# A change to a kernel

A Trainium2 kernel in Tile. Each change is traced through the code before it is run; then its result is given, and at the end why.

## The inputs

The reference program's inputs, by name, type and shape:

~~~text
L0_attn_x: float32 [4, 1024, 128]
L0_attn_W_in: float32 [128, 512]
L0_attn_conv_w: float32 [256, 4]
L0_attn_conv_b: float32 [256]
L0_attn_W_xproj: float32 [256, 40]
L0_attn_W_dt: float32 [8, 256]
L0_attn_b_dt: float32 [256]
L0_attn_A_log: float32 [256, 16]
L0_attn_D: float32 [256]
L0_attn_W_out: float32 [256, 128]
L0_ffn_wg: float32 [128, 8]
L0_ffn_w1: float32 [8, 128, 512]
L0_ffn_b1: float32 [8, 512]
L0_ffn_w2: float32 [8, 512, 128]
L0_ffn_b2: float32 [8, 128]
L1_attn_Wq: float32 [128, 128]
L1_attn_Wk: float32 [128, 128]
L1_attn_Wv: float32 [128, 128]
L1_attn_Wo: float32 [128, 128]
L1_attn_Wf1: float32 [128, 8]
L1_attn_Wf2: float32 [8, 128]
L1_attn_Wg1: float32 [128, 8]
L1_attn_Wg2: float32 [8, 128]
L1_attn_norm_weight: float32 [128]
L1_ffn_phi_w: float32 [2048, 128]
L1_ffn_phi_b: float32 [2048]
L1_ffn_expert_w: float32 [64, 128, 128]
L1_ffn_expert_b: float32 [64, 128]
~~~

## The kernel

This version passes the check below. Parts that the changes do not touch are left out, as marked.

~~~python
from contextlib import ExitStack
from types import SimpleNamespace
import concourse.bass as bass
import concourse.tile as tile
from concourse import mybir
from concourse._compat import with_exitstack
from concourse.masks import make_identity, make_upper_triangular
F32 = mybir.dt.float32
I32 = mybir.dt.int32
BF16 = mybir.dt.bfloat16
AF = mybir.ActivationFunctionType
ALU = mybir.AluOpType
AX = mybir.AxisListType
PSUM = bass.MemoryType.PSUM
DRAM = bass.MemoryType.DRAM
P = 128
B, S, D = 4, 1024, 128
T = B * S
NT = T // P
EPS = 1e-5
E, K, H, CAP = 8, 2, 512, 1024
NHC = H // P
NSLOT = E * CAP
NSB = NSLOT // P
DI, DS, DC, DR = 256, 16, 4, 8
NC = DI // P
XO = (0, 32, 64)
POOL_STATES = frozenset(n for n in range(DS) if n * 6 % DS >= 6)
NE, PS = 64, 32
NS = NE * PS
NSC = NS // P
NH, HD = 16, 8
GO = 32
ENGINES = {
    mybir.EngineType.PE, mybir.EngineType.DVE, mybir.EngineType.Activation,
    mybir.EngineType.Pool,
}
COLS = {}
# ... lines 39 to 49 left out
NCOLS = _n
@with_exitstack
def macaron_kernel(ctx: ExitStack, tc: tile.TileContext, a: dict, out: bass.AP):
    nc = tc.nc
    const = ctx.enter_context(tc.tile_pool(name="const", bufs=1))
    small = ctx.enter_context(tc.tile_pool(name="small", bufs=2))
    dram = ctx.enter_context(tc.tile_pool(name="dram", bufs=1, space=DRAM))
    x = const.tile([P, NT, D], F32, name="x")
    x_in = a["x"].rearrange("b (j p) d -> p (b j) d", p=P)
    for j in range(0, NT, 4):
        nc.sync.dma_start(out=x[:, j : j + 4, :], in_=x_in[:, j : j + 4, :])
    def load(name, shape, pool=const, eng=nc.scalar):
        t = pool.tile(shape, F32, name=name, tag=name)
        eng.dma_start(out=t, in_=a[name])
        return t
    cols = load("cols", [P, NCOLS])
    wg = load("wg", [D, E])
    ident = const.tile([P, P], F32, name="ident")
    make_identity(nc, ident)
    eps_t = const.tile([P, 1], F32, name="eps_t")
    nc.gpsimd.memset(eps_t, EPS)
    half_t = const.tile([P, 1], F32, name="half_t")
    nc.gpsimd.memset(half_t, -0.5)
    y2_d = dram.tile([K * T + NSLOT, D], F32, name="y2_d")
    zero = const.tile([P, 512], F32, name="zero")
    nc.gpsimd.memset(zero, 0.0)
    nc.sync.dma_start(
        out=y2_d[: K * T, :].rearrange("(p r) d -> p (r d)", p=P).rearrange(
            "p (r c) -> p r c", c=512
        ),
        in_=zero.unsqueeze(1).to_broadcast([P, K * T * D // P // 512, 512]),
    )
    def ln_begin(tag):
        return (
            const.tile([P, NT, 2], F32, name=f"mv{tag}"),
            const.tile([P, NT], F32, name=f"rstd{tag}"),
            const.tile([P, NT], F32, name=f"nmr{tag}"),
        )
    def ln_sums(ln, j0, n=4):
        for j in range(j0, j0 + n):
            st = small.tile([P, 6], F32, name="st", bufs=4)
            nc.vector.bn_stats(st, x[:, j, :])
            nc.vector.bn_aggr(ln[0][:, j, :], st)
    def ln_eps(ln, j0, n=4):
        nc.vector.tensor_scalar(
            ln[1][:, j0 : j0 + n], ln[0][:, j0 : j0 + n, 1], EPS, None, ALU.add
        )
    def ln_stats(ln, j0, n=4):
        ln_sums(ln, j0, n)
        ln_eps(ln, j0, n)
    def ln_pow(ln, j0, n=4):
        js = slice(j0, j0 + n)
        nc.gpsimd.tensor_tensor(
            ln[1][:, js], ln[1][:, js], half_t.to_broadcast([P, n]), ALU.pow
        )
    def ln_minus(ln, j0, n=4):
        mv, rstd, nmr = ln
        js = slice(j0, j0 + n)
        nc.vector.scalar_tensor_tensor(
            nmr[:, js], mv[:, js, 0], -1.0, rstd[:, js], ALU.mult, ALU.mult
        )
    def ln_root(ln, j0, n=4):
        ln_pow(ln, j0, n)
        ln_minus(ln, j0, n)
    def ln_group(ln, j0):
        ln_stats(ln, j0)
        ln_root(ln, j0)
    def ln_stats_act(ln, j0, n=4):
        mv, rstd, nmr = ln
        js = slice(j0, j0 + n)
        junk = small.tile([P, D], F32, name="junk")
# ... lines 121 to 130 left out
    def ln_root_pool(ln, j0, n=4):
        _, rstd, nmr = ln
        js = slice(j0, j0 + n)
        nc.gpsimd.tensor_tensor(
            rstd[:, js], rstd[:, js], half_t.to_broadcast([P, n]), ALU.pow
        )
        nc.gpsimd.tensor_tensor(nmr[:, js], nmr[:, js], rstd[:, js], ALU.mult)
# ... lines 138 to 151 left out
    def ln_apply(dst, j, ln):
        _, rstd, nmr = ln
        nc.scalar.activation(
            dst, x[:, j, :], AF.Identity, bias=nmr[:, j : j + 1], scale=rstd[:, j : j + 1]
        )
    def moe_routes(tag, tp):
        xn_d = dram.tile([T, D], F32, name=f"xn_d{tag}")
        def iota(name, shape, pattern, base=0, mult=0, dtype=F32):
            t = tp.tile(shape, dtype, name=name)
            nc.gpsimd.iota(
                t, pattern, base=base, channel_multiplier=mult,
                allow_small_or_imprecise_dtypes=True,
            )
            return t
        tri_f = tp.tile([P, P], F32, name="tri_f")
        make_upper_triangular(nc, tri_f, val=1.0, diag=False)
        tri = tp.tile([P, P], BF16, name="tri")
        nc.gpsimd.tensor_copy(tri, tri_f)
        ones = tp.tile([P, P], BF16, name="ones")
# ... lines 171 to 175 left out
        keep = tp.tile([P, E, K * NT], F32, name="keep")
        nc.gpsimd.memset(keep, 1.0)
        nc.gpsimd.memset(keep[:, :, 0:1], 0.0)
        mask = tp.tile([P, E, 1 + K * NT], BF16, name="mask")
# ... lines 180 to 183 left out
        m = tp.tile([P, K, NT], F32, name="m")
        t1 = tp.tile([P, NT], F32, name="t1")
        end = tp.tile([P, K, NT], F32, name="end")
        sc = tp.tile([P, NT, E], F32, name="sc")
        eq = tp.tile([P, NT, E], F32, name="eq")
        xn_v = xn_d.rearrange("(j p) d -> p j d", p=P)
        lgs = tp.tile([P, NT, E], F32, name="lgs")
        def tiles(j, ln, eng, xp, ps, tag=None):
            xn = xp.tile([P, 4, D], F32, name="xr")
            for i in range(4):
                ln_apply(xn[:, i, :], j + i, ln)
            yield
            pt = ps.tile([P, 4, P], F32, name="pt", tag=tag or "pt")
            for i in range(4):
                nc.tensor.transpose(pt[:, i, :], xn[:, i, :], ident)
            yield
            eng.dma_start(out=xn_v[:, j : j + 4, :], in_=xn)
            xT = xp.tile([P, 4, P], F32, name="xrT")
            nc.scalar.copy(xT, pt)
            yield
            lg = ps.tile([P, 4, E], F32, name="lg", tag=tag or "lg")
            for i in range(4):
                nc.tensor.matmul(lg[:, i, :], xT[:, i, :], wg, start=True, stop=True)
            yield
            nc.scalar.copy(lgs[:, j : j + 4, :], lg)
            yield
        def top_two(j0, w):
            js = slice(j0, j0 + w)
            lg = lgs[:, js, :]
            bc = [P, w, E]
            rev_b = rev.unsqueeze(1).to_broadcast(bc)
            s_, q_ = lg, eq[:, js, :]
            for k in range(K):
                o = 1 + k * NT + js.start
                mk = mask[:, :, o : o + w].rearrange("p e j -> p j e")
                nc.vector.tensor_reduce(m[:, k, js], s_, AX.X, ALU.max)
                nc.vector.tensor_tensor(
                    q_, s_, m[:, k, js].unsqueeze(2).to_broadcast(bc), ALU.is_equal
                )
                nc.vector.tensor_tensor(q_, q_, rev_b, ALU.mult)
                nc.vector.tensor_reduce(t1[:, js], q_, AX.X, ALU.max)
                t1_b = t1[:, js].unsqueeze(2).to_broadcast(bc)
                nc.vector.tensor_tensor(mk, rev_b, t1_b, ALU.is_equal)
                if k + 1 < K:
                    nc.vector.scalar_tensor_tensor(
                        sc[:, js, :], mk, -1e30, s_, ALU.mult, ALU.add
                    )
                    s_ = sc[:, js, :]
                nc.vector.tensor_scalar(
                    end[:, k, js], t1[:, js], -float(CAP), float((E + 1) * CAP),
                    ALU.mult, ALU.add,
                )
        def slots(src, dest, gate):
            with ExitStack() as s1:
                sp = s1.enter_context(tc.tile_pool(name=f"rslot{tag}", bufs=1))
                wk = s1.enter_context(tc.tile_pool(name=f"rwork{tag}", bufs=4))
                ps1 = s1.enter_context(tc.tile_pool(name=f"rps1{tag}", bufs=1, space=PSUM))
                colp = ps1.tile([P, P], F32, name="colp")
                nc.scalar.copy(colp, col)
                C = K * NT
                tot = ps1.tile([P, E * C], F32, name="tot")
                nc.tensor.matmul(tot, ones, mask[:, :, 0:C], start=True, stop=True)
                pre = ps1.tile([P, E * C], F32, name="pre")
                nc.tensor.matmul(pre, tri, mask[:, :, 1:], start=True, stop=True)
                pos = sp.tile([P, E * C], F32, name="pos")
# ... lines 249 to 254 left out
                slot = sp.tile([P, C], F32, name="slot")
# ... lines 256 to 259 left out
                full = sp.tile([P, C], F32, name="full")
                nc.vector.tensor_tensor(full, slot, end_f, ALU.is_ge)
                slot_i = sp.tile([P, C], I32, name="slot_i")
# ... lines 263 to 265 left out
                hl_i = sp.tile([P, 2, C], I32, name="hl_i")
                nc.vector.tensor_scalar(hl_i[:, 0, :], slot_i, P - 1, None, ALU.bitwise_and)
                nc.vector.tensor_scalar(hl_i[:, 1, :], slot_i, 7, None, ALU.logical_shift_right)
                hl = sp.tile([P, 2, C], BF16, name="hl")
                nc.vector.tensor_copy(hl, hl_i)
                inv = ps1.tile([P, 2, NSB], F32, name="inv")
                W = 8
                for c0 in range(0, C, W):
                    cs = slice(c0, c0 + W)
                    lo = wk.tile([P, W, P], BF16, name="lo")
# ... lines 276 to 280 left out
                    hi = wk.tile(hb, BF16, name="hi")
# ... lines 282 to 285 left out
                    hv = wk.tile([P, W, 2, NSB], BF16, name="hv")
# ... lines 287 to 295 left out
                none = sp.tile([P, NSB], F32, name="none")
                nc.vector.tensor_scalar(none, inv[:, 1, :], 0.0, None, ALU.is_equal)
                nc.vector.tensor_tensor(none, none, spare, ALU.mult)
                row = sp.tile([P, NSB], F32, name="row")
# ... lines 300 to 305 left out
                d = sp.tile([P, NT], F32, name="d")
                nc.gpsimd.tensor_tensor(d, m[:, 1, :], m[:, 0, :], ALU.subtract)
                nc.scalar.activation(d, d, AF.Exp)
                g1 = sp.tile([P, NT], F32, name="g1")
# ... lines 310 to 316 left out
    def moe_experts(w1, w2, b2, tag, xn_d, src, dest):
        with ExitStack() as s1:
            gp = s1.enter_context(tc.tile_pool(name=f"gath{tag}", bufs=20))
            wk = s1.enter_context(tc.tile_pool(name=f"ework{tag}", bufs=3))
            ps = s1.enter_context(tc.tile_pool(name=f"eps{tag}", bufs=2, space=PSUM))
            psh = s1.enter_context(tc.tile_pool(name=f"epsh{tag}", bufs=4, space=PSUM))
            NBLK = NSB // 4
            gs, dTs, hTs, eos = {}, {}, {}, {}
            spacer = wk.tile([P, 1], F32, name="spacer")
            def gather(c):
                gs[c] = gp.tile([P, D], F32, name="g")
                nc.gpsimd.indirect_dma_start(
                    out=gs[c], out_offset=None, in_=xn_d,
                    in_offset=bass.IndirectOffsetOnAxis(ap=src[:, c : c + 1], axis=0),
                )
            def scatter(c):
                d = nc.gpsimd.indirect_dma_start(
                    out=y2_d,
                    out_offset=bass.IndirectOffsetOnAxis(ap=dest[:, c : c + 1], axis=0),
                    in_=eos[c // 4][:, c % 4, :], in_offset=None,
                )
                tc.declare_no_dep(d.ins, group=f"rows{tag}", reason="rows of their own")
                tc.add_to_no_dep_group(f"rows{tag}", d.ins)
            def turn(blk):
                pt = ps.tile([P, 4, P], F32, name="pt")
                for i in range(4):
                    nc.tensor.transpose(pt[:, i, :], gs.pop(blk * 4 + i), ident)
                dTs[blk] = wk.tile([P, 4 * P], F32, name="dT")
                nc.vector.tensor_copy(dTs[blk], pt.rearrange("p i q -> p (i q)"))
            def hidden(blk):
                e = blk * 4 * P // CAP
                dT = dTs.pop(blk)
                hT = hTs[blk] = wk.tile([P, NHC, 4 * P], F32, name="hT")
                for hc in range(NHC):
                    ph = psh.tile([P, 4 * P], F32, name="ph")
# ... lines 352 to 358 left out
            def output(blk):
                e = blk * 4 * P // CAP
                hT = hTs.pop(blk)
                po = ps.tile([P, 4, D], F32, name="po")
# ... lines 363 to 368 left out
                eos[blk] = wk.tile([P, 4, D], F32, name="eo", bufs=4)
# ... lines 370 to 372 left out
            AHEAD = 4
# ... lines 374 to 394 left out
    def combine(gate, ln, n=2, tag=None):
        y_v = y2_d[: K * T, :].rearrange("(k j p) d -> p k j d", k=K, p=P)
        ys = {}
        def bring(j, yp):
            if j < NT:
                y = ys[j] = yp.tile([P, K, 4, D], F32, name="y", tag=tag or "y")
                for k in range(K):
                    nc.sync.dma_start(out=y[:, k, :, :], in_=y_v[:, k, j : j + 4, :])
        def second(j, i):
            nc.vector.scalar_tensor_tensor(
                ys[j][:, 1, i, :], ys[j][:, 1, i, :], gate[:, 1, j + i : j + i + 1],
                x[:, j + i, :], ALU.mult, ALU.add,
            )
# ... lines 408 to 436 left out
        return bring, pieces
    def run(pieces):
        for _ in pieces:
            pass
    def mamba_layer(ln, ln_next, first, route, rxp):
        HB = 512
        NJ = HB // P
        bc_d = dram.tile([B, 2, 2, DS, HB], F32, name="bc_d")
        with ExitStack() as s:
            wp = s.enter_context(tc.tile_pool(name="mw", bufs=1))
            xp = s.enter_context(tc.tile_pool(name="mx", bufs=2))
            bp = s.enter_context(tc.tile_pool(name="mb", bufs=2))
            tp = s.enter_context(tc.tile_pool(name="mtmp", bufs=2))
            wk = s.enter_context(tc.tile_pool(name="mwork", bufs=4))
            ps = s.enter_context(tc.tile_pool(name="mps", bufs=1, space=PSUM))
            psb = s.enter_context(tc.tile_pool(name="mpsb", bufs=1, space=PSUM))
            psa = s.enter_context(tc.tile_pool(name="mpsa", bufs=4, space=PSUM))
            psy = s.enter_context(tc.tile_pool(name="mpsy", bufs=1, space=PSUM))
# ... lines 455 to 458 left out
            cw = wp.tile([P, DC, DI], F32, name="cw")
# ... lines 460 to 464 left out
            def col(name, c):
                i = COLS[name].start + c
                return cols[:, i : i + 1]
            A = wp.tile([P, NC * DS], F32, name="A")
            nc.scalar.activation(A, cols[:, COLS["A_log"]], AF.Exp)
            nc.vector.tensor_scalar(A, A, -1.0, None, ALU.mult)
            dg = wp.tile([P, NC, P], F32, name="dg")
            for c in range(NC):
                nc.vector.tensor_scalar(dg[:, c, :], ident, col("D", c), None, ALU.mult)
            xTs = [wp.tile([P, DC - 1 + S], F32, name=f"xT{i}") for i in range(2)]
            for t in xTs:
                nc.gpsimd.memset(t[:, 0 : DC - 1], 0.0)
            def prologue(b, h, r, ps=ps, tag="mm"):
# ... lines 478 to 481 left out
                for i in range(NJ):
                    g = b * (S // P) + h * NJ + i
                    xn = wk.tile([P, D], F32, name="xn")
# ... lines 485 to 488 left out
                pt = ps.tile([P, NJ, P], F32, name="pt", tag=tag)
# ... lines 490 to 494 left out
                zs = bp.tile([P, NC, HB], F32, name="zs", bufs=3)
                uc = bp.tile([P, NC, HB], F32, name="uc")
                pu = None
                for q in range(2 * NC + 1):
# ... lines 499 to 506 left out
                    if q < 2 * NC:
                        pu = ps.tile([P, HB], F32, name="pu", tag=tag)
# ... lines 509 to 524 left out
                dbc = r["dbc"] = bp.tile([XO[2] + DS, HB], F32, name="dbc")
                pp = ps.tile([P, HB], F32, name="pp", tag=tag)
# ... lines 527 to 538 left out
                delta = bp.tile([P, HB, NC], F32, name="delta")
                du = bp.tile([P, HB, NC], F32, name="du")
                e = tp.tile([P, HB, NC], F32, name="e")
                pd = None
                for c in range(NC + 1):
# ... lines 544 to 550 left out
                    if c < NC:
                        pd = ps.tile([P, HB], F32, name="pd", tag=tag)
# ... lines 553 to 558 left out
                w = tp.tile([P, HB, NC], F32, name="w")
                nc.scalar.activation(w, e, AF.Identity, bias=one_t)
                yield
                l = tp.tile([P, HB, NC], F32, name="l")
# ... lines 563 to 573 left out
            one_t = wp.tile([P, 1], F32, name="one_t")
            nc.gpsimd.memset(one_t, 1.0)
            NG = 4
            carry = {}
            def fetch(r, n):
                b, h = r["b"], r["h"]
                if n % NG == 0:
                    r["C", n // NG] = wk.tile([P, NG, HB], F32, name="Cs", bufs=3)
# ... lines 582 to 585 left out
                if n in POOL_STATES:
                    r["B", n] = wk.tile([P, HB], F32, name="Bs")
# ... lines 588 to 590 left out
                else:
                    r["B", n] = psb.tile([P, HB], F32, name="pb")
# ... lines 593 to 598 left out
            def feed(r, n):
                eng = nc.gpsimd if n in POOL_STATES else nc.vector
                dBu = r["dBu", n] = wk.tile([P, HB, NC], F32, name="dBu")
                eng.tensor_tensor(
                    dBu, r["du"], r.pop(("B", n)).unsqueeze(2).to_broadcast([P, HB, NC]),
                    ALU.mult,
                )
            def decay(r, n):
                for c in range(NC):
                    dA = r["dA", n, c] = psa.tile([P, HB], F32, name="dA")
                    nc.scalar.activation(
                        dA, r["delta"][:, :, c], AF.Exp,
                        scale=A[:, c * DS + n : c * DS + n + 1],
                    )
            def scan(r, n):
                b, h = r["b"], r["h"]
                dBu = r.pop(("dBu", n))
                hst = r["h", n] = wk.tile([P, HB, NC], F32, name="hst")
                for c in range(NC):
                    nc.vector.tensor_tensor_scan(
                        hst[:, :, c], r.pop(("dA", n, c)), dBu[:, :, c],
                        0.0 if h == 0 else carry[b][:, c, n : n + 1],
                        ALU.mult, ALU.add,
                    )
            def keep(r, n):
                b = r["b"]
                if r["h"] == 0:
                    if n == 0:
                        carry[b] = xp.tile([P, NC, DS], F32, name="carry")
                    nc.scalar.copy(carry[b][:, :, n], r["h", n][:, HB - 1, :])
            def times_c(r, n):
                hc = r["hc", n] = wk.tile([P, HB, NC], F32, name="hc", bufs=3)
                Cs = r["C", n // NG][:, n % NG, :]
                nc.gpsimd.tensor_tensor(
                    hc, r.pop(("h", n)), Cs.unsqueeze(2).to_broadcast([P, HB, NC]), ALU.mult
                )
            def sums(r, n):
                if n == 0:
                    r["py"] = psy.tile([P, NC, HB], F32, name="py")
# ... lines 638 to 647 left out
            def epilogue(r):
                zs = r["zs"]
                nc.vector.tensor_tensor(zs, zs, r["py"], ALU.mult)
                yield
                yield
                po = ps.tile([P, NJ, D], F32, name="po", tag="mm")
# ... lines 654 to 674 left out
            def at(f, k):
                if 0 <= k < len(units):
                    f(rs[units[k][0]], units[k][1])
            with tc.manual_schedule(engines=ENGINES):
# ... lines 679 to 693 left out
                LEAD = 5
# ... lines 695 to 717 left out
    MAX_B = 8.0
    MAX_N2 = 2.0
    def soft_weights(pool):
        phiN = load("phiT", [D, NS], pool)
        pbc = pool.tile([P, NSC], F32, name="pbc")
        flag = pool.tile([1, 1], I32, name="flag")
        with (
            tc.tile_pool(name="fold", bufs=2) as wk,
            tc.tile_pool(name="foldp", bufs=2, space=PSUM) as ps,
        ):
            pb = wk.tile([NSC, P], F32, name="pb", bufs=1)
            nc.scalar.dma_start(out=pb, in_=a["phib"].rearrange("(c p) -> c p", p=P))
            ones = wk.tile([P, P], F32, name="ones", bufs=1)
            nc.gpsimd.memset(ones, 1.0)
            n2 = wk.tile([P, NS // 512], F32, name="n2", bufs=1)
            for q in range(NS // 512):
                qs = slice(q * 512, (q + 1) * 512)
                sq = wk.tile([P, 512], F32, name="sq")
                nc.scalar.activation(sq, phiN[:, qs], AF.Square)
                pn = ps.tile([P, 512], F32, name="pn")
                nc.tensor.matmul(pn, ones, sq, start=True, stop=True)
                nc.vector.tensor_reduce(n2[:, q : q + 1], pn, AX.X, ALU.max)
                pr = ps.tile([P, 512], F32, name="pr")
# ... lines 741 to 745 left out
            pt = ps.tile([P, 512], F32, name="pt", tag="pn")
            nc.tensor.transpose(pt[:, :NSC], pb, ident[:NSC, :NSC])
            nc.scalar.copy(pbc, pt[:, :NSC])
            ab = wk.tile([P, 1], F32, name="ab", bufs=1)
# ... lines 750 to 753 left out
            pc = ps.tile([P, 512], F32, name="pc", tag="pr")
            nc.tensor.matmul(pc[:, 0:1], ones, ab, start=True, stop=True)
            nm = wk.tile([P, 1], F32, name="nm", bufs=1)
# ... lines 757 to 761 left out
            pb_d = dram.tile([1, NS], F32, name="pb_d")
# ... lines 763 to 765 left out
    def expert_weights(pool):
        ew = load("ew", [D, NE, D], pool)
        eb = pool.tile([P, NSC, D], F32, name="eb")
        for g in range(4):
            nc.scalar.dma_start(
                out=eb[g * PS : (g + 1) * PS, :, :].rearrange("p c d -> p (c d)"),
                in_=a["eb"][g].partition_broadcast(PS),
            )
        return ew, eb
    def group_sum(pool):
        smod = pool.tile([P, 4, PS], F32, name="smod")
        sm0 = pool.tile([P, PS], F32, name="sm0")
        nc.vector.tensor_reduce(
            sm0, ident.rearrange("p (g s) -> p s g", s=PS), AX.X, ALU.add
        )
        nc.vector.tensor_copy(smod, sm0.unsqueeze(1).to_broadcast([P, 4, PS]))
        return smod
    def soft_bounded(phiN, phiM, pbc, ew, eb, tag, ln, first=None, rest=None, after=None, last=False, yp=None):
        TB = 512
        HS = NS // 2
        NG = HS // PS
        NK = 2 * NT
        NQ = NS // 512
        CS = NSC // 2
        NB = T // TB
        out_v = out.rearrange("b (j p) d -> p (b j) d", p=P)
        with ExitStack() as s:
            sp = s.enter_context(tc.tile_pool(name=f"soft{tag}", bufs=1))
            xnp = s.enter_context(tc.tile_pool(name=f"sxn{tag}", bufs=3))
            ep = s.enter_context(tc.tile_pool(name=f"sep{tag}", bufs=3))
            dp = s.enter_context(tc.tile_pool(name=f"sdp{tag}", bufs=4))
            lp = s.enter_context(tc.tile_pool(name=f"slp{tag}", bufs=14))
            wk = s.enter_context(tc.tile_pool(name=f"swk{tag}", bufs=4))
            psl = s.enter_context(tc.tile_pool(name=f"spl{tag}", bufs=2, space=PSUM))
            psm = s.enter_context(tc.tile_pool(name=f"spm{tag}", bufs=4, space=PSUM))
            xT = sp.tile([P, T], F32, name="xT")
            nc.gpsimd.memset(xT[96:P, :], 1.0)
            yt = sp.tile([P, NSC, D], F32, name="yt")
            nmh = sp.tile([P, NT, 2], F32, name="nmh")
            nm = sp.tile([P, NT], F32, name="nm")
            nm_d = dram.tile([1, T], F32, name=f"nm_d{tag}")
            smod = group_sum(sp)
            xns, pts, ls, exs, sms, dms, px = {}, {}, {}, {}, {}, {}, {}
            def norm(j):
                g, i = divmod(j, 4)
                if i == 0:
                    xns[g] = xnp.tile([P, 4, D], F32, name="xn")
                ln_apply(xns[g][:, i, :], j, ln)
            def turn(g):
                pts[g] = psl.tile([P, HS], F32, name="pt", tag="l")
                for i in range(4):
                    nc.tensor.transpose(
                        pts[g][:, i * P : (i + 1) * P], xns[g][:, i, :], ident
                    )
            def take(g):
                nc.scalar.copy(
                    xT[: D - 1, g * TB : (g + 1) * TB], pts.pop(g)[: D - 1, :TB]
                )
            def logits(k):
                j, hf = divmod(k, 2)
                l = ls[k] = psl.tile([P, HS], F32, name="l", tag="l")
                for q in range(2):
                    o = hf * HS + q * 512
                    nc.tensor.matmul(
                        l[:, q * 512 : (q + 1) * 512], xT[:, j * P : (j + 1) * P],
                        phiN[:, o : o + 512], start=True, stop=True,
                    )
                nc.vector.tensor_reduce(nmh[:, j, hf : hf + 1], l, AX.X, ALU.min)
            def expo(k):
                j, hf = divmod(k, 2)
                exs[k] = ep.tile([P, NG, PS], F32, name="ex", tag="e")
                nc.scalar.activation(
                    exs[k].rearrange("p n s -> p (n s)"), ls.pop(k), AF.Exp,
                    bias=nmh[:, j, hf : hf + 1], scale=-1.0,
                )
            def total(k):
                sm = sms[k] = wk.tile([P, NG], F32, name="sm")
                nc.vector.tensor_reduce(sm, exs[k], AX.X, ALU.add)
                nc.vector.reciprocal(sm, sm)
            def weigh(k):
                dms[k] = dp.tile([P, NG, PS], F32, name="dm", tag="d")
                nc.gpsimd.tensor_tensor(
                    dms[k], exs.pop(k), sms.pop(k).unsqueeze(2).to_broadcast([P, NG, PS]),
                    ALU.mult,
                )
            def spread(k):
                j, hf = divmod(k, 2)
                dmf = dms.pop(k).rearrange("p n s -> p (n s)")
                for q in range(2):
                    if j == 0:
                        px[hf * 2 + q] = psm.tile([P, 512], F32, name="px", tag="m")
                    nc.tensor.matmul(
                        px[hf * 2 + q], xns[j // 4][:, j % 4, :],
                        dmf[:, q * 512 : (q + 1) * 512],
                        start=(j == 0), stop=(j == NT - 1),
                    )
            def maxima(j0, n):
                js = slice(j0, j0 + n)
                nc.vector.tensor_reduce(nm[:, js], nmh[:, js, :], AX.X, ALU.min)
                pt = psl.tile([P, HS], F32, name="pt", tag="l")
                nc.tensor.transpose(pt[:n, :P], nm[:, js], ident)
                mr = wk.tile([NT, P], F32, name="mr", bufs=2)
                nc.scalar.copy(mr[:n, :], pt[:n, :P])
                ts = slice(j0 * P, (j0 + n) * P)
                nc.sync.dma_start(
                    out=nm_d[:, ts].rearrange("o (j p) -> (o j) p", p=P), in_=mr[:n, :]
                )
                nc.sync.dma_start(out=xT[D - 1 : D, ts], in_=nm_d[:, ts])
            mids = [{} for _ in range(NQ)]
            def mid_a(q):
                r = mids[q]
                xs = ep.tile([P, 4, P], F32, name="xs", tag="e")
# ... lines 878 to 881 left out
                pt = r["pt"] = psm.tile([P, 4, P], F32, name="pt", tag="m")
                for i in range(4):
                    nc.tensor.transpose(pt[:, i, :], xs[:, i, :], ident)
                mv = wk.tile([P, 4, 2], F32, name="smv")
                for i in range(4):
                    st = small.tile([P, 6], F32, name="st", bufs=4)
                    nc.vector.bn_stats(st, pt[:, i, :])
                    nc.vector.bn_aggr(mv[:, i, :], st)
                rs = r["rs"] = wk.tile([P, 4], F32, name="srs")
                nc.vector.tensor_scalar(rs, mv[:, :, 1], EPS, None, ALU.add)
                nc.gpsimd.tensor_tensor(rs, rs, half_t.to_broadcast([P, 4]), ALU.pow)
                nr = r["nr"] = wk.tile([P, 4], F32, name="snr")
                nc.vector.scalar_tensor_tensor(nr, mv[:, :, 0], -1.0, rs, ALU.mult, ALU.mult)
            def mid_b(q):
                r = mids[q]
                th = dp.tile([P, 4, P], F32, name="th", tag="d")
# ... lines 898 to 902 left out
                pt = psm.tile([P, 4, P], F32, name="pt", tag="m")
                for i in range(4):
                    nc.tensor.transpose(pt[:, i, :], th[:, i, :], ident)
                r["xq"] = dp.tile([P, 4 * P], F32, name="xq", tag="d")
                nc.vector.tensor_copy(r["xq"], pt.rearrange("p i q -> p (i q)"))
            def mid_c(q):
                c = q * 4
                pe = psm.tile([P, 4, D], F32, name="pe", tag="m")
# ... lines 911 to 921 left out
            def clogits(u):
                t, c = divmod(u, CS)
                pl = pls[u] = psl.tile([P, 2, TB], F32, name="pl", tag="l")
                for i in range(2):
                    nc.tensor.matmul(
                        pl[:, i, :], phiM[:, (2 * c + i) * P : (2 * c + i + 1) * P],
                        xT[:, t * TB : (t + 1) * TB], start=True, stop=True,
                    )
            def cexpo(u):
                t, c = divmod(u, CS)
                pl = pls.pop(u)
                L = Ls[u] = lp.tile([P, 2, TB], F32, name="L")
# ... lines 934 to 938 left out
                if c == 1:
                    accs[t] = ep.tile([P, 2, TB], F32, name="acc", tag="e")
# ... lines 941 to 943 left out
                if c == CS - 1:
                    acc = accs[t]
                    accs[t] = dp.tile([P, TB], F32, name="acc1", tag="d")
                    nc.gpsimd.tensor_tensor(accs[t], acc[:, 0, :], acc[:, 1, :], ALU.add)
            def denom(t):
                pd = psm.tile([P, TB], F32, name="pd", tag="m")
                nc.tensor.matmul(
                    pd, smod.rearrange("p g s -> p (g s)"), accs.pop(t), start=True, stop=True
                )
                rds[t] = psm.tile([P, TB], F32, name="rd", tag="m")
                nc.vector.reciprocal(rds[t], pd)
            def cweigh(u):
                t = u // CS
                nc.vector.tensor_tensor(
                    Ls[u], Ls[u], rds[t].unsqueeze(1).to_broadcast([P, 2, TB]), ALU.mult
                )
            def mix(u):
                t, c = divmod(u, CS)
                if c == 0:
                    pys[t] = psm.tile([P, TB], F32, name="py", tag="m")
                L = Ls.pop(u)
# ... lines 965 to 969 left out
                if c == CS - 1:
                    yTs[t] = dp.tile([P, TB], F32, name="yT", tag="d")
                    nc.scalar.copy(yTs[t], pys.pop(t))
            def finish(t):
                po = psm.tile([P, 4, P], F32, name="po", tag="m")
                yT = yTs.pop(t)
                for i in range(4):
                    nc.tensor.transpose(po[:, i, :], yT[:, i * P : (i + 1) * P], ident)
                x4 = x[:, t * 4 : t * 4 + 4, :]
                nc.vector.scalar_tensor_tensor(x4, po, 0.5, x4, ALU.mult, ALU.add)
                if after:
                    after(t * 4)
                if last:
                    nc.sync.dma_start(out=out_v[:, t * 4 : t * 4 + 4, :], in_=x4)
            LAG = 3
            SEAM = 3
            WL, XL = 10, 12
# ... lines 987 to 1040 left out
    def soft_layer(phiT, ew, eb, tag, ln, after=None, last=False):
        with ExitStack() as s:
            sp = s.enter_context(tc.tile_pool(name=f"soft{tag}", bufs=1))
            xT = sp.tile([P, T], F32, name="xT")
            nc.gpsimd.memset(xT[96:P, :], 1.0)
            yt = sp.tile([P, NSC, D], F32, name="yt")
            mp = sp.tile([P, NT, PS], F32, name="mp")
            smod = group_sum(sp)
            with ExitStack() as s1:
                mid = s1.enter_context(tc.tile_pool(name=f"smid{tag}", bufs=1))
                xs = mid.tile([P, NS], F32, name="xs")
                with ExitStack() as s2:
                    d1 = s2.enter_context(tc.tile_pool(name=f"sd{tag}", bufs=3))
                    xnp = s2.enter_context(tc.tile_pool(name=f"sxn{tag}", bufs=3))
                    psx = s2.enter_context(
                        tc.tile_pool(name=f"spsx{tag}", bufs=1, space=PSUM)
                    )
                    ps = s2.enter_context(
                        tc.tile_pool(name=f"sps{tag}", bufs=2, space=PSUM)
                    )
                    px = psx.tile([P, NS], F32, name="px")
                    HS = NS // 2
                    NG = HS // PS
                    bc = [P, NG, PS]
                    for j0 in range(0, NT, 4):
                        xn = xnp.tile([P, 4, D], F32, name="xn")
                        pt = ps.tile([P, HS], F32, name="pt", tag="l")
# ... lines 1068 to 1076 left out
                        for i in range(4):
                            j = j0 + i
                            mh = d1.tile([P, 2, PS], F32, name="mh")
                            for hf in range(2):
                                l = ps.tile([P, HS], F32, name="l", tag="l")
# ... lines 1082 to 1089 left out
                                mx = d1.tile([P, NG], F32, name="mx")
                                nc.vector.tensor_reduce(mx, l3, AX.X, ALU.max)
                                ex = d1.tile([P, NG, PS], F32, name="ex")
# ... lines 1093 to 1099 left out
                                tr = d1.tile([P, NG, PS // 2], F32, name="tr")
# ... lines 1101 to 1106 left out
                                sm = d1.tile([P, NG], F32, name="sm")
                                nc.vector.tensor_reduce(sm, tr[:, :, :w], AX.X, ALU.add)
                                nc.vector.reciprocal(sm, sm)
                                dm = d1.tile([P, NG, PS], F32, name="dm")
# ... lines 1111 to 1129 left out
                ps = s1.enter_context(tc.tile_pool(name=f"smps{tag}", bufs=2, space=PSUM))
                xt = mid.tile([P, NSC, D], F32, name="xt")
                smv = mid.tile([P, NSC, 2], F32, name="smv")
                for c in range(0, NSC, 4):
                    pt = ps.tile([P, 4, P], F32, name="pt")
# ... lines 1135 to 1139 left out
                    for i in range(4):
                        st = small.tile([P, 6], F32, name="st", bufs=4)
                        nc.vector.bn_stats(st, xt[:, c + i, :])
                        nc.vector.bn_aggr(smv[:, c + i, :], st)
                srs = mid.tile([P, NSC], F32, name="srs")
                nc.scalar.activation(srs, smv[:, :, 1], AF.Sqrt, bias=eps_t)
                nc.vector.reciprocal(srs, srs)
                for c in range(0, NSC, 4):
                    pt = ps.tile([P, 4, P], F32, name="pt")
# ... lines 1149 to 1157 left out
                    xq = mid.tile([P, 4 * P], F32, name="xq", bufs=2)
                    nc.vector.tensor_copy(xq, pt.rearrange("p i q -> p (i q)"))
                    pe = ps.tile([P, 4, D], F32, name="pe")
# ... lines 1161 to 1170 left out
            with ExitStack() as s1:
                lp = s1.enter_context(tc.tile_pool(name=f"sl{tag}", bufs=2))
                wk = s1.enter_context(tc.tile_pool(name=f"swk{tag}", bufs=2))
                psl = s1.enter_context(tc.tile_pool(name=f"spl{tag}", bufs=2, space=PSUM))
                psm = s1.enter_context(tc.tile_pool(name=f"spm{tag}", bufs=2, space=PSUM))
                psy = s1.enter_context(tc.tile_pool(name=f"spy{tag}", bufs=2, space=PSUM))
                TB = 512
                out_v = out.rearrange("b (j p) d -> p (b j) d", p=P)
                def logits(t):
                    ts = slice(t * TB, (t + 1) * TB)
                    mr = wk.tile([P, 4, 4, PS], F32, name="mr")
# ... lines 1182 to 1184 left out
                    pm = psm.tile([P, TB], F32, name="pm", tag="m")
# ... lines 1186 to 1191 left out
                    mb = wk.tile([P, TB], F32, name="mb")
                    nc.scalar.copy(mb, pm)
                    L = lp.tile([P, NSC, TB], F32, name="L")
                    acc = wk.tile([P, 2, TB], F32, name="acc")
                    for c in range(0, NSC, 2):
                        pl = psl.tile([P, 2, TB], F32, name="pl")
# ... lines 1198 to 1212 left out
                def mix(t, L, acc):
                    pd = psm.tile([P, TB], F32, name="pd", tag="m")
# ... lines 1215 to 1219 left out
                    rd = psm.tile([P, TB], F32, name="rd", tag="m")
                    nc.vector.reciprocal(rd, pd)
                    py = psy.tile([P, TB], F32, name="py")
# ... lines 1223 to 1232 left out
                    yT = wk.tile([P, TB], F32, name="yT")
                    nc.scalar.copy(yT, py)
                    po = psy.tile([P, 4, P], F32, name="po", tag="py")
# ... lines 1236 to 1250 left out
    def gla_layer(ln, ln_next):
        with ExitStack() as s:
            wp = s.enter_context(tc.tile_pool(name="gw", bufs=1))
            bp = s.enter_context(tc.tile_pool(name="gb", bufs=2))
            wk = s.enter_context(tc.tile_pool(name="gwork", bufs=2))
            ps = s.enter_context(tc.tile_pool(name="gps", bufs=2, space=PSUM))
            psv = s.enter_context(tc.tile_pool(name="gpsv", bufs=2, space=PSUM))
            pso = s.enter_context(tc.tile_pool(name="gpso", bufs=2, space=PSUM))
# ... lines 1259 to 1262 left out
            blk = wp.tile([P, NH, HD], F32, name="blk")
# ... lines 1264 to 1272 left out
            sel = wp.tile([P, 2, 2, NH], F32, name="sel")
# ... lines 1274 to 1276 left out
            bsrc = wp.tile([P, 2, HD // 2, 2, NH], F32, name="bsrc")
# ... lines 1278 to 1283 left out
            spread_w = wp.tile([P, 2, P], F32, name="spread_w")
            ph = ps.tile([P, 4, P], F32, name="ph", tag="mm")
# ... lines 1286 to 1290 left out
            hsel = wp.tile([P, 32], F32, name="hsel")
# ... lines 1292 to 1295 left out
            hq = wp.tile([P, 4, 4, 32], F32, name="hq")
            nc.gpsimd.memset(hq, 0.0)
            hback = wp.tile([P, 4, P], F32, name="hback")
            ph = ps.tile([P, 4, P], F32, name="ph", tag="mm")
# ... lines 1300 to 1306 left out
            HB = 512
            NJ = HB // P
            NV = 2
            steps = [(p, i) for p in range(2) for i in range(0, HD // 2, NV)]
            halves = [(b, h) for b in range(B) for h in range(2)]
            NU = len(steps)
            rs = [{} for _ in halves]
            sts, qss, pvs = {}, {}, {}
            def prologue(u):
                r = rs[u]
                j0 = u * NJ
                pt = ps.tile([P, NJ, P], F32, name="pt", tag="mm")
                for i in range(NJ):
                    g = j0 + i
                    xn = wk.tile([P, D], F32, name="xn", bufs=4)
                    ln_apply(xn, g, ln)
                    nc.tensor.transpose(pt[:, i, :], xn, ident)
                xT = bp.tile([P, HB], F32, name="xT")
                nc.scalar.copy(xT, pt.rearrange("p i q -> p (i q)"))
                yield
                qkv = r["qkv"] = bp.tile([P, 3, HB], F32, name="qkv")
                for i in range(2):
                    pq = ps.tile([P, HB], F32, name="pq", tag="mm")
# ... lines 1330 to 1332 left out
                pq = ps.tile([P, HB], F32, name="pq", tag="mm")
                nc.tensor.matmul(pq, wqkv[:, 2, :], xT, start=True, stop=True)
                nc.scalar.copy(qkv[:, 2, :], pq)
                p1 = ps.tile([P, HB], F32, name="p1", tag="mm")
                nc.tensor.matmul(p1[: GO + HD, :], wfg1, xT, start=True, stop=True)
                lr = bp.tile([GO + HD, HB], F32, name="lr")
                nc.scalar.copy(lr, p1[: GO + HD, :])
                yield
                fg = r["fg"] = bp.tile([P, 2, HB], F32, name="fg", bufs=3)
                for i, o in enumerate((0, GO)):
                    p2 = ps.tile([P, HB], F32, name="p2", tag="mm")
# ... lines 1344 to 1348 left out
            def spread(k):
                p, i0 = steps[k % NU]
                pvs[k] = psv.tile([P, NV, HB], F32, name="pv")
                for i in range(NV):
                    qd = slice((i0 + i) * 32, (i0 + i + 1) * 32)
                    nc.tensor.matmul(
                        pvs[k][:, i, :], spread_w[qd, p, :], rs[k // NU]["qkv"][qd, 2, :],
                        start=True, stop=True,
                    )
            def times_k(k):
                nc.vector.tensor_tensor(
                    pvs[k], pvs[k],
                    rs[k // NU]["qkv"][:, 1, :].unsqueeze(1).to_broadcast([P, NV, HB]),
                    ALU.mult,
                )
            def scan(k):
                r = rs[k // NU]
                kv = pvs.pop(k)
                st = sts[k] = wk.tile([P, NV, HB], F32, name="st", bufs=NU + 2)
                for i in range(NV):
                    nc.vector.tensor_tensor_scan(
                        st[:, i, :], r["fg"][:, 0, :], kv[:, i, :],
                        0.0 if halves[k // NU][1] == 0 else sts[k - NU][:, i, HB - 1 : HB],
                        ALU.mult, ALU.add,
                    )
            def times_q(k):
                qss[k] = wk.tile([P, NV, HB], F32, name="qs", bufs=3)
                nc.gpsimd.tensor_tensor(
                    qss[k], sts[k],
                    rs[k // NU]["qkv"][:, 0, :].unsqueeze(1).to_broadcast([P, NV, HB]),
                    ALU.mult,
                )
            def sums(k):
                r = rs[k // NU]
                p, i0 = steps[k % NU]
                if k % NU == 0:
                    r["po"] = pso.tile([P, HB], F32, name="po")
                qs = qss.pop(k)
                for i in range(NV):
                    nc.tensor.matmul(
                        r["po"][(i0 + i) * 32 : (i0 + i + 1) * 32, :],
                        sel[:, p, :, :].rearrange("e r h -> e (r h)"), qs[:, i, :],
                        start=(p == 0), stop=(p == 1),
                    )
            def epilogue(u):
                r = rs[u]
                og = wk.tile([P, HB], F32, name="og")
# ... lines 1396 to 1398 left out
                sq = wk.tile([P, HB], F32, name="sq")
                nc.scalar.activation(sq, og, AF.Square)
                pm = ps.tile([P, P], F32, name="pm", tag="mm")
# ... lines 1402 to 1406 left out
                rn = wk.tile([P, P], F32, name="rn")
# ... lines 1408 to 1410 left out
                pr = ps.tile([P, HB], F32, name="pr", tag="mm")
# ... lines 1412 to 1417 left out
                py = ps.tile([P, NJ, D], F32, name="py", tag="mm")
# ... lines 1419 to 1426 left out
                if u < 2:
                    ln_stats(ln_next, u * NJ)
                yield
            NK = NU * len(halves)
            with tc.manual_schedule(engines=ENGINES):
                for _ in prologue(0):
                    pass
# ... lines 1434 to 1436 left out
                for k in range(NK + 6):
# ... lines 1438 to 1446 left out
                    if 2 <= k < NK + 2:
                        sums(k - 2)
                    next(ahead, None)
                    if k >= NU + 2 and k % NU == 2:
                        behind = epilogue(k // NU - 1)
                    next(behind, None)
    def moe_weights(pool):
        w1 = load("w1", [D, E, H], pool, nc.sync)
        w2 = load("w2", [P, E, NHC, D], pool, nc.sync)
        b2 = pool.tile([P, E, D], F32, name="b2")
        nc.sync.dma_start(
            out=b2.rearrange("p e d -> p (e d)"), in_=a["b2"].partition_broadcast(P)
        )
        return w1, w2, b2
    lns = [ln_begin(i) for i in range(6)]
    gates = [const.tile([P, K, NT], F32, name=f"gate{i}") for i in range(2)]
    src = const.tile([P, NSB], I32, name="src")
    dest = const.tile([P, NSB], I32, name="dest")
    for j in range(0, NT, 4):
        ln_group(lns[0], j)
    with tc.tile_pool(name="moewa", bufs=1) as wpool:
        weights = moe_weights(wpool)
        with tc.tile_pool(name="rtmpa", bufs=1) as tp:
            route = moe_routes("a", tp)
            with (
                tc.tile_pool(name="rxa", bufs=4) as xp,
                tc.tile_pool(name="rpsa", bufs=2, space=PSUM) as ps,
            ):
                for j in range(0, NT, 4):
                    run(route.tiles(j, lns[0], nc.scalar, xp, ps))
                    if j % 8 == 4:
                        route.top_two(j - 4, 8)
            route.slots(src, dest, gates[0])
        moe_experts(*weights, "a", route.xn_d, src, dest)
    spool = ctx.enter_context(tc.tile_pool(name="softw", bufs=1, side="right"))
    phiN, pbc, flag = soft_weights(spool)
    with tc.tile_pool(name="rtmpb", bufs=1, side="right") as tp:
        route = moe_routes("b", tp)
        with tc.tile_pool(name="rxb", bufs=1) as rxp:
            mamba_layer(lns[1], lns[2], combine(gates[0], lns[1], 4, "hst"), route, rxp)
        wpool = ctx.enter_context(ExitStack())
        weights = moe_weights(wpool.enter_context(tc.tile_pool(name="moewb", bufs=1)))
        route.slots(src, dest, gates[1])
    spool2 = ctx.enter_context(tc.tile_pool(name="softw2", bufs=1, side="right"))
    ew, eb = expert_weights(spool2)
    phiM = spool2.tile([D, NS], F32, name="phiM")
    nc.scalar.copy(phiM, phiN)
    mone = spool2.tile([1, 512], F32, name="mone")
    nc.vector.memset(mone, -1.0)
    nc.sync.dma_start(
        out=phiM[D - 1 : D, :].rearrange("o (r c) -> o r c", c=512),
        in_=mone.unsqueeze(1).to_broadcast([1, NS // 512, 512]),
    )
    moe_experts(*weights, "b", route.xn_d, src, dest)
    wpool.close()
    def behind_soft(soft):
        gla_layer(lns[4], lns[5])
        ln_root(lns[5], 0, 8)
        soft("b", lns[5], rest=lambda j, _: ln_pieces(lns[5], j), last=True)
    def after(j):
        ln_group(lns[4], j)
    bounded = nc.values_load(flag, min_val=0, max_val=1)
    with tc.If(bounded > 0) as cmp:
        def soft(*a_, **k_):
            soft_bounded(phiN, phiM, pbc, ew, eb, *a_, **k_)
        with tc.tile_pool(name="yb", bufs=2) as yp:
            soft("a", lns[3], combine(gates[1], lns[3]), after=after, yp=yp)
        behind_soft(soft)
    with cmp.Else():
        def soft(*a_, **k_):
            rest = k_.pop("rest", None)
            if rest:
                for j in range(8, NT, 4):
                    run(rest(j, None))
            soft_layer(phiN, ew, eb, *a_, **k_)
        nc.scalar.activation(phiN, phiN, AF.Copy, scale=-1.0)
        with tc.tile_pool(name="yc", bufs=2) as yp:
            bring, pieces = combine(gates[1], lns[3])
            bring(0, yp)
            bring(4, yp)
            for j in range(0, NT, 4):
                run(pieces(j, yp))
        soft("a", lns[3], after=after)
        behind_soft(soft)
def kernel(**inputs):
    import numpy as np
    import concourse.bacc as bacc
    from concourse.bass_utils import run_bass_kernel_spmd
    i = {k: np.asarray(v) for k, v in inputs.items()}
    ac = np.ascontiguousarray
    def per_partition(v):
        v = v.reshape((-1, P) + v.shape[1:])
        return np.moveaxis(v, 1, 0).reshape(P, -1)
    def vh(v, axis=0):
        v = np.moveaxis(v, axis, 0)
        v = v.reshape((NH, HD) + v.shape[1:]).swapaxes(0, 1).reshape(v.shape)
        return np.moveaxis(v, 0, axis)
# ... lines 1544 to 1583 left out
    args = {
        n[3:]: nc.dram_tensor(
# ... lines 1586 to 1589 left out
    out = nc.dram_tensor("out", (B, S, D), F32, kind="ExternalOutput").ap()
# ... lines 1591 to 1595 left out
~~~

## The check

Each version is built for the chip and then run in the instruction-level simulator with its race detector on. The run must end, and the outputs must be finite and agree with the reference within bounds. A version can fail by a data race, a semaphore race, a deadlock, NaN or inf, wrong values, a read of memory that it has not written, or a refusal by the build. The simulator fills memory that was never written with NaN and refuses most reads of bytes that still belong to an earlier tile. Tile gives a tile its slot at its first write; tiles of one tag take their slots in the order in which the code first writes them, while other ready work may be reordered; a deadlock over slots is found when the kernel is built.

## Change 1, to the kernel above

~~~diff
--- before.py
+++ after.py
@@ -56,8 +56,6 @@
     dram = ctx.enter_context(tc.tile_pool(name="dram", bufs=1, space=DRAM))
     x = const.tile([P, NT, D], F32, name="x")
     x_in = a["x"].rearrange("b (j p) d -> p (b j) d", p=P)
-    for j in range(0, NT, 4):
-        nc.sync.dma_start(out=x[:, j : j + 4, :], in_=x_in[:, j : j + 4, :])
     def load(name, shape, pool=const, eng=nc.scalar):
         t = pool.tile(shape, F32, name=name, tag=name)
         eng.dma_start(out=t, in_=a[name])
@@ -73,12 +71,13 @@
     y2_d = dram.tile([K * T + NSLOT, D], F32, name="y2_d")
     zero = const.tile([P, 512], F32, name="zero")
     nc.gpsimd.memset(zero, 0.0)
-    nc.sync.dma_start(
-        out=y2_d[: K * T, :].rearrange("(p r) d -> p (r d)", p=P).rearrange(
-            "p (r c) -> p r c", c=512
-        ),
-        in_=zero.unsqueeze(1).to_broadcast([P, K * T * D // P // 512, 512]),
-    )
+    def clear():
+        nc.sync.dma_start(
+            out=y2_d[: K * T, :].rearrange("(p r) d -> p (r d)", p=P).rearrange(
+                "p (r c) -> p r c", c=512
+            ),
+            in_=zero.unsqueeze(1).to_broadcast([P, K * T * D // P // 512, 512]),
+        )
     def ln_begin(tag):
         return (
             const.tile([P, NT, 2], F32, name=f"mv{tag}"),
@@ -1462,20 +1461,34 @@
     gates = [const.tile([P, K, NT], F32, name=f"gate{i}") for i in range(2)]
     src = const.tile([P, NSB], I32, name="src")
     dest = const.tile([P, NSB], I32, name="dest")
-    for j in range(0, NT, 4):
-        ln_group(lns[0], j)
     with tc.tile_pool(name="moewa", bufs=1) as wpool:
-        weights = moe_weights(wpool)
         with tc.tile_pool(name="rtmpa", bufs=1) as tp:
             route = moe_routes("a", tp)
             with (
                 tc.tile_pool(name="rxa", bufs=4) as xp,
                 tc.tile_pool(name="rpsa", bufs=2, space=PSUM) as ps,
             ):
-                for j in range(0, NT, 4):
-                    run(route.tiles(j, lns[0], nc.scalar, xp, ps))
-                    if j % 8 == 4:
-                        route.top_two(j - 4, 8)
+                def front(j):
+                    ln_stats(lns[0], j)
+                    ln_pow(lns[0], j)
+                    yield
+                    ln_minus(lns[0], j)
+                    yield from route.tiles(j, lns[0], nc.sync, xp, ps)
+                with tc.manual_schedule(engines=ENGINES | {mybir.EngineType.SP}):
+                    for j in range(0, NT, 4):
+                        nc.sync.dma_start(out=x[:, j : j + 4, :], in_=x_in[:, j : j + 4, :])
+                    flight = []
+                    for j in range(0, NT + 32, 4):
+                        if j < NT:
+                            flight.append(front(j))
+                        for f in flight:
+                            next(f, None)
+                        if j == NT:
+                            weights = moe_weights(wpool)
+                            clear()
+                        if j == NT + 4:
+                            route.top_two(0, NT - 8)
+                route.top_two(NT - 8, 8)
             route.slots(src, dest, gates[0])
         moe_experts(*weights, "a", route.xn_d, src, dest)
     spool = ctx.enter_context(tc.tile_pool(name="softw", bufs=1, side="right"))
~~~

### Trace

1. The diff, hunk by hunk.
- Hunk 1 removes the eight `nc.sync` loads of `x` from the head of the kernel.
- Hunk 2 wraps the zero fill of `y2_d[: K * T, :]` in `clear()`. Its source is still `zero`.
- Hunk 3 removes the loop of `ln_group(lns[0], j)` and the early `weights = moe_weights(wpool)`. It adds the generator `front(j)` and a `manual_schedule` over `ENGINES` plus SP. The `x` loads move inside it, and a `flight` list steps the fronts.
- `weights` and `clear()` now come at `j == NT`, `top_two(0, NT - 8)` at `j == NT + 4`, and `top_two(NT - 8, 8)` after the block.
- The DMA engine given to `tiles` changes from `nc.scalar` to `nc.sync`. Tags touched: `xr` and `xrT` (4 slots each), `pt` and `lg` (2 PSUM slots each), `st` (4 slots).

2. Moved `x` loads. The first reader of `x` is `nc.vector.bn_stats(st, x[:, j, :])` in `ln_sums`, reached from `front`. All eight loads are written before `flight = []`, so each reader follows its load in code order and Tile makes the dependency. The printed lines between the old place and the new one only define functions that use `x`. The item closes at `for j in range(0, NT, 4): nc.sync.dma_start(out=x[...` standing ahead of the flight loop.

3. Moved zero fill. `clear()` writes rows 0 to K*T-1 of `y2_d` at trip `j == 32`. The printed writer of the same rows is `scatter` in `moe_experts`, called after the `with` block; the reader is `bring` in `combine`, later still. `zero` was set by `nc.gpsimd.memset(zero, 0.0)` long before. Fill, then scatter, then read is still the code order.

4. Moved weights. `weights` is bound at `j == 32`, which `range(0, NT + 32, 4)` = 0, 4, ..., 60 does contain, so the name exists at `moe_experts(*weights, ...)`. Pool `moewa` is open around the whole block, so the tiles have a home. The loads read only DRAM inputs, so on the SP queue they need nothing from later work.

5. Stages of one front, counted by calls to `next`:
- Call 1: `ln_stats`, `ln_pow`, yield.
- Call 2: `ln_minus`, then `tiles` up to its first yield, which is four `ln_apply` into `xr`.
- Call 3: four transposes into `pt`.
- Call 4: the DMA of `xn` to `xn_v`, and `nc.scalar.copy(xT, pt)`.
- Call 5: four matmuls into `lg`.
- Call 6: `nc.scalar.copy(lgs[:, j : j + 4, :], lg)`.
- Call 7: the generator ends; later calls return `None`.
Front f (j = 4f, f = 0..7) is appended at trip f and stepped in that same trip. So call s of front f falls in trip f + s - 1.

6. Do the slots suffice under fixed engine order? `xr` is first written in trip f + 1 and last read by call 4 in trip f + 3. Front f + 4 takes the same slot in trip f + 5, two trips after the release. `pt` is written in trip f + 2 and read in f + 3; front f + 2 writes its own in f + 4. `lg` is written in f + 4 and read in f + 5; front f + 2 needs the slot in f + 6. `xrT` lives across trips f + 3 and f + 4 with four slots. Each release is traced before the write that needs it, so no cycle arises here.

7. PSUM: two slots for `pt` and two for `lg`. `[P, 4, P]` in fp32 is 2048 bytes, one bank; `lg` is padded to one bank. That makes four banks of eight. Four transposes share a bank but nothing accumulates between them, and each of the four `lg` matmuls is a whole group into its own columns. The Trainium skill's PSUM page says a second start clears the bank's written bits and not its data, so the earlier columns keep their values.

8. Engine and operand check. `eng` is now `nc.sync`, and the transfer is a plain fp32 copy from SBUF to DRAM, which SP may issue. `ln_pow` runs on Pool on SBUF columns; `ln_minus` runs on DVE in the next call. `ln_apply` reads `nmr` and `rstd` after both in code order. The pair equals the old `ln_root`.

9. Last trips. Front 7 makes call 6 in trip 7 + 5 = 12 (`j == 48`). The loop has 16 trips, so all eight fronts finish inside it, and `route.top_two(NT - 8, 8)` after the block reads `lgs` tiles 24 to 31, written by fronts 6 and 7 in trips 11 and 12. That call finds its data.

10. The early `top_two`. `if j == NT + 4: route.top_two(0, NT - 8)` fires at j = 36, which is trip 9. It has js = `slice(0, 24)`, so `lg = lgs[:, js, :]` covers tiles 0 to 23, the tiles of fronts 0 to 5. Has front 5 made call 6 by then? Call 6 of front f is in trip f + 5:
- front 0: trip 5
- front 3: trip 8
- front 4: trip 9, inside `for f in flight`, before the `if`
- front 5: trip 10, that is j = 40.
In trip 9, front 5 makes call 5, the matmuls into `lg`. Its copy into `lgs[:, 20:24, :]` is traced one trip later.

11. Recount of the offset, since it decides. Trip 0 appends front 0 and makes its call 1; trip 5 makes its call 6. For front 5: trip 5 call 1, trip 6 call 2, trip 7 call 3, trip 8 call 4, trip 9 call 5, trip 10 call 6. The first yield in `front` is a stage of its own, and `yield from` hands out all five yields of `tiles`. The count holds.

12. Does anything else write `lgs[:, 20:24, :]` first? `lgs = tp.tile([P, NT, E], F32, name="lgs")` stands directly before `def tiles`, with no memset between. The only printed writer is the copy in `tiles`. The left-out lines inside `moe_routes` before it come before `lgs` is created, and the remaining part of `slots` runs later. The tile has its slot from front 0's copy in trip 5, but tiles 20 to 23 (4 × 8 floats per partition) have no writer yet.

13. Can scheduling repair the order? Dependencies follow code order: the reader `nc.vector.tensor_reduce(m[:, k, js], s_, AX.X, ALU.max)` precedes the copy, so the copy becomes a write after a read and is made to wait. ScalarE waiting there forms no cycle, since the DVE reads do not depend on that copy. The read therefore goes first on every schedule.

14. Consequence. At this point no earlier printed pool has been closed over that space, so the bytes are untouched and hold the simulator's NaN. The maximum, `is_equal` and the route slots for 512 of the 4096 tokens would then be built on it.

15. Weighing. The queue order, slots, banks and moved DMAs all close. The one fault is certain: `top_two(0, 24)` in trip 9 reads four tiles of `lgs` that front 5 writes in trip 10. It is met as a read of memory never written; wrong routing would only follow later. The forecast is a failure by the unwritten read.

Verdict before the run: it reads memory that it has not written, or goes out of bounds (chance of passing: 4 in 100).

### Result

The version read memory that it had not written, or went out of bounds.

~~~text
RuntimeError: Attempt to read data for sbuf tensor lgs_136 (id: 49) accessed memory that's partially uninitialized
~~~

## Trying a fix

Step 10 found it: `lgs_136` is the tile `lgs`, and its partially uninitialized part is tiles 20 to 23 at j = 36. A repair must place `route.top_two(0, NT - 8)` after front 5's copy, so its test becomes `NT + 8`; the later `top_two(NT - 8, 8)` is sound.

~~~diff
--- before.py
+++ after.py
@@ -1487,5 +1487,5 @@
                             weights = moe_weights(wpool)
                             clear()
-                        if j == NT + 4:
+                        if j == NT + 8:
                             route.top_two(0, NT - 8)
                 route.top_two(NT - 8, 8)
~~~

At j = 40 the flight loop makes front 5's sixth call before the test, so all 24 tiles of `lgs` have writers ahead of the reads. The range still reaches 40, and no tile or slot is added. DVE has no front work left after trip 8, so the later place delays no front. The remaining risk is a second fault that the first hid, in the moved loads or the fixed SP order; the printed lines show none. Chance of passing: 92 in 100.

The patched version passed the check.

The run confirms that the read of `lgs` now follows its writers, and that no second fault shows in the simulator; the patched version was not run on a chip. The patch cures the fault and gives up only one trip of the early start. Calling `top_two` for 20 tiles at j = 36 and for the other 12 after the block would serve too. The moved loads and `clear()` passed only together, so neither is proven alone.

## Why change 1 failed

The deciding rule is that Tile's dependencies follow code order, and the message agrees with it: a read traced ahead of the only writer of its bytes gets no wait on that writer; the pair is recorded as write after read. Before the change, `run(route.tiles(...))` drove each group to its last stage before `route.top_two(j - 4, 8)` was called. A chip would be harmed as well (not run): the reduction would take leftover SBUF bytes as logits of 512 tokens.

The trace in hindsight. The forecast was right, and by the true cause. Steps 10 and 11 decided it, and their count holds, as do those of steps 5, 9 and 12. Step 14 rested on the view that no earlier pool had left data in that space; the message's "partially uninitialized" bears that out. The pass of the patched version settles for the simulator the slots, the moved loads and the late `clear()` of steps 2 to 8, taken together.

To carry over. When straight calls become staged generators stepped in one loop, count for the last item a consumer reads the trip in which its final stage runs, and compare it with the trip of the consumer's call. Where the two trips are the same, the order of the code within the trip decides.
